# A change to a kernel

A Trainium2 kernel in raw Bass. Each change is traced through the code before it is run; then its result is given, and at the end why.

## The inputs

From the reference program:

~~~python
kernel_name = 'mk_gnn_preln_d4_gnn_r8_5c631a'
~~~

The reference program's inputs, by name, type and shape:

~~~text
x: float32 [12500, 64]
src: int32 [200000]
dst: int32 [200000]
edge_attr_64: float32 [200000, 64]
edge_weight: float32 [200000]
edge_weight_n2: float32 [200000]
L0_gnn_msg_W1: float32 [192, 64]
L0_gnn_msg_b1: float32 [64]
L0_gnn_msg_W2: float32 [64, 64]
L0_gnn_msg_b2: float32 [64]
L0_gnn_upd_W1: float32 [128, 64]
L0_gnn_upd_b1: float32 [64]
L0_gnn_upd_W2: float32 [64, 64]
L0_gnn_upd_b2: float32 [64]
L1_gnn_W: float32 [64, 64]
L1_gnn_b: float32 [64]
L1_gnn_deg_coeff: float32 [2]
L1_gnn_coeff_param: float32 [3]
L1_gnn_scale_param: float32 [1]
L2_gnn_W1_l: float32 [64, 64]
L2_gnn_b1_l: float32 [64]
L2_gnn_W1_r: float32 [64, 64]
L2_gnn_W2_l: float32 [64, 64]
L2_gnn_b2_l: float32 [64]
L2_gnn_W2_r: float32 [64, 64]
L3_gnn_attn_w: float32 [128, 1]
L3_gnn_lin_w: float32 [64, 128]
L3_gnn_lin_b: float32 [64]
~~~

## The kernel

This version passes the check below. Parts that the changes do not touch are left out, as marked.

~~~python
from contextlib import ExitStack
import concourse.bass as bass
from concourse import mybir
P = 128
D = 64
TPC = 8
CE = P * TPC
U = 4
GT = 10
NEG = -1.0e30
BIG = 1.0e30
TOP = 96
SB = 256
TG = 30
GE = P * TG
KF = 5
# ... lines 17 to 26 left out
        self.sem, self.before = sem, 0
    def at(self, g):
        return self.before + g + 1
def gnn_kernel(nc, a, out):
# ... lines 31 to 34 left out
    NPAD = NT * P
# ... lines 36 to 40 left out
    NGR = -(-E // GE)
    NSB = -(-N // SB)
    TWICE_G = NGR * GE - E
    assert NGR % 2 and NSB % 2 and NSB // 2 == 24 and E >= GE
    with ExitStack() as ctx:
        def sb(name, shape, dt=F32):
            return ctx.enter_context(nc.sbuf_tensor(name, shape, dt))
        def sem(name):
            return ctx.enter_context(nc.semaphore(name))
# ... lines 50 to 64 left out
        X = sb("X", [P, NT, D])
# ... lines 66 to 85 left out
        before_j = sb("before_j", [TG, TG], BF16)
# ... lines 87 to 107 left out
        ps = ctx.enter_context(nc.psum_tensor("ps", [P, 8, 512], F32))
# ... lines 109 to 126 left out
        with nc.Block() as block:
# ... lines 128 to 161 left out
            def _(pool):
                pool.memset(ident[:], 0.0).then_inc(s_i, 1)
                pool.memset(lower[:], 1.0).then_inc(s_i, 1)
                pool.iota(iota_f[:], [[1, P]], base=0, channel_multiplier=0, allow_small_or_imprecise_dtypes=True).then_inc(s_i, 1)
                pool.iota(trash[:], [[1, 1]], base=N, channel_multiplier=1, allow_small_or_imprecise_dtypes=True).then_inc(s_i, 1)
                pool.wait_ge(s_i, 4)
                pool.affine_select(out=ident[:], in_=ident[:], compare_op=ALU.not_equal, fill=1.0, base=0,
                                   pattern=[[-1, P]], channel_multiplier=1).then_inc(s_i, 1)
                pool.affine_select(out=lower[:], in_=lower[:], compare_op=ALU.is_gt, fill=0.0, base=0,
# ... lines 171 to 173 left out
                pool.memset(before_j[:], 1.0).then_inc(s_i, 1)
                pool.memset(ones30[:], 1.0).then_inc(s_i, 1)
                pool.iota(iota256[:], [[1, SB]], base=1, channel_multiplier=0, allow_small_or_imprecise_dtypes=True).then_inc(s_i, 1)
                pool.iota(iota_p1[:], [[P, 2]], base=1, channel_multiplier=1, allow_small_or_imprecise_dtypes=True).then_inc(s_i, 1)
                pool.wait_ge(s_i, 12)
                pool.affine_select(out=upper[:], in_=upper[:], compare_op=ALU.is_gt, fill=0.0, base=0,
                                   pattern=[[1, P]], channel_multiplier=-1).then_inc(s_i, 1)
                pool.affine_select(out=before_j[:], in_=before_j[:], compare_op=ALU.is_gt, fill=0.0, base=0,
# ... lines 182 to 212 left out
        def tiles_of(b, n, lo, hi):
            return ps[:, b, 0:n * SPAN].rearrange("p (t m) -> p t m", m=SPAN)[:, :, lo:hi]
# ... lines 215 to 229 left out
        def phase(name, take, plan, rows):
            with ExitStack() as scratch:
                used = []
                def pair(n, shape):
                    return [scratch.enter_context(nc.sbuf_tensor(f"{name}_{n}{k}", shape, F32)) for k in range(2)]
# ... lines 235 to 243 left out
                def done(ins, step):
                    if step not in steps:
                        steps[step] = Step(sem("node_" + step))
                    if step not in used:
                        used.append(step)
                    ins.then_inc(steps[step].sem, 1)
                def after(eng, step, g, back=0):
                    if step not in steps:
                        steps[step] = Step(sem("node_" + step))
                    if not (isinstance(g, int) and g < back):
                        eng.wait_ge(steps[step].sem, steps[step].at(g - back))
                def rows_left(eng, k, s, turn):
                    if not (isinstance(turn, int) and turn < 2):
                        eng.wait_ge(out_sem[k][s], outs[k] + (turn - 1) * 16)
                def store(k):
                    table, buf, cols, step, _ = rows[k]
                    def f(sp, g, s, turn):
                        after(sp, step, g)
                        hold(sp)
                        with nc.allow_non_contiguous_dma("a column of scores"):
                            sp.dma_start(node_rows(table, g), group_of(T, g) if buf == "T" else src_of[buf][s][:, :, 0:cols]).then_inc(out_sem[k][s], 16)
# ... lines 265 to 280 left out
                def v_mean(dve, g, s, turn):
                    after(dve, "mean", g)
                    for b, t0, n in parts:
                        ins = dve.tensor_tensor(tN[s][:, t0:t0 + n, :], tiles_of(FIRST + b, n, 0, D),
                                                each(rdeg[:, bass.ds(g * GT + t0, n)], n), ALU.mult)
# ... lines 286 to 289 left out
                    if take == "sage1":
                        after(dve, "hi", g, 2)
# ... lines 292 to 296 left out
                def v_soft(dve, g, s, turn):
# ... lines 298 to 304 left out
                    for b, t0, n in parts:
                        ins = dve.tensor_tensor(tN[s][:, t0:t0 + n, :], tiles_of(FIRST + b, n, 0, D), each(st[s][:, 1, t0:t0 + n], n), ALU.mult)
# ... lines 307 to 311 left out
                def v_xc(dve, g, s, turn):
# ... lines 313 to 317 left out
                    done(dve.tensor_scalar(st[s][:, 1, :], st[s][:, 0, :], 1.0 / D, None, ALU.mult), "avg")
# ... lines 319 to 323 left out
                def v_h(dve, g, s, turn):
# ... lines 325 to 327 left out
                    done(dve.scalar_tensor_tensor(hN[s][:, :, 0:D], xc[s][:], 0.0, each(st[s][:, 4, :]), ALU.max, ALU.mult), "h")
# ... lines 329 to 333 left out
                def v_rest(dve, g, s, turn):
                    after(dve, "hi", g)
# ... lines 336 to 354 left out
                def v_wh(dve, g, s, turn):
# ... lines 356 to 362 left out
                    dve.scalar_tensor_tensor(group_of(X, g), rN[s][:, :, 0:D], coef[:, 12:13], group_of(X, g), ALU.mult, ALU.add)
# ... lines 364 to 386 left out
                def a_hi(act, g, s, turn):
                    after(act, "row" if take == "msg" else "h", g)
                    hold(act)
                    done(act.activation(piece(g, 0), whole(s), ACT.Copy), "hi")
# ... lines 391 to 446 left out
                def p_own(pe, g, s, turn):
                    after(pe, "hT", g)
                    if take == "msg":
                        after(pe, "pre", g, -2 if not isinstance(g, int) or g + 2 < NG else -(NG - 1 - g))
# ... lines 451 to 465 left out
                def groups(eng, plan):
                    def iteration(i, k, hi):
                        for lag, f in plan:
                            s = k - lag
                            if s < hi and not (isinstance(i, int) and i * 2 + s < 0):
# ... lines 471 to 476 left out
                    for k in range(2, 2 + max(lag for lag, _ in plan)):
# ... lines 478 to 481 left out
                def _(sp):
                    if sync_plan:
                        groups(sp, sync_plan)
# ... lines 485 to 488 left out
                def _(dve):
# ... lines 490 to 492 left out
                    groups(dve, [(lag, made["v_" + f]) for lag, f in plan["v"]])
                ones[0] += total_ones[0]
                @block.scalar
                def _(act):
                    if plan["a"]:
                        groups(act, [(lag, made["a_" + f]) for lag, f in plan["a"]])
                @block.tensor
                def _(pe):
                    if ones[0]:
                        pe.wait_ge(s_ones, ones[0])
                    groups(pe, [(lag, made["p_" + f]) for lag, f in plan["p"]])
# ... lines 504 to 539 left out
        def edge_pass(name, stages, src_table, cols, bufs, programs, rows_user, oh_user="sums", win_user="pre",
                      last_stage="acc", win_table=None, wcols=0, edges=False, oht=F32):
            with ExitStack() as scope:
                S = {n: scope.enter_context(nc.semaphore(f"{name}_{n}")) for n in stages.split()}
                loaded = [scope.enter_context(nc.semaphore(f"{name}_loaded{k}")) for k in range(2)]
                def buf(n, shape, dt=F32, k=2):
                    return [scope.enter_context(nc.sbuf_tensor(f"{name}_{n}{i}", shape, dt)) for i in range(k)]
# ... lines 547 to 565 left out
                with nc.Fori(0, rounds) as r:
                    def at(c, back=0):
                        return c + (1 + U - back)
                    def chunks(eng, *stages):
                        def iteration(i, k, lo, hi):
                            for lag, body in stages:
                                s = k - lag
                                if lo <= s < hi:
                                    body((i * U) + s, s % U, i + (s // U + 1), isinstance(i, int) and i * U + s == C - 1)
# ... lines 575 to 579 left out
                        for k in range(U + max(lag for lag, _ in stages)):
# ... lines 581 to 586 left out
                    def run(eng, key):
                        chunks(eng, *[(lag, lambda c, h, turn, last, f=f: f(K, eng, c, h, turn)) for lag, f in programs[key]])
# ... lines 589 to 597 left out
                    with nc.Block() as block:
                        if load_inc:
                            @block.sync
                            def _(sp):
                                def body(c, h, turn, last):
                                    b = h % 2
                                    if win_table is not None:
                                        first = sp.value_load(base_i[0:1, bass.ds(c, 1)], min_val=0, max_val=N)
                                        sp.wait_ge(S[win_user], at(c, 2))
                                        hold(sp)
                                        with nc.allow_non_contiguous_dma("a window's column"):
                                            sp.dma_start(B["win"][b][:], win_table[bass.ds(first, P), 0:wcols]).then_inc(loaded[b], 16)
                                    if edges:
                                        sp.wait_ge(S["edge_turned"], at(c, 2))
                                        hold(sp)
                                        lo = E - CE if last else c * CE
                                        rows = a["edge_attr_64"][bass.ds(lo, CE), :].rearrange("(p j) d -> p j d", j=TPC)
                                        sp.dma_start(B["edge"][b][:], rows).then_inc(loaded[b], 16)
                                chunks(sp, (0, body))
# ... lines 617 to 684 left out
        def msg_dve_split(K, dve, c, h, turn):
            S, B, at, b = K["S"], K["B"], K["at"], h % 2
            hi, mid, lo = (B["winp"][b][:, k * D:(k + 1) * D] for k in range(3))
            K["wait_loads"](dve, h, turn)
            dve.wait_ge(S["pre"], at(c, 2))
            dve.tensor_copy(hi, B["win"][b][:]).then_inc(S["wp_hi"], 1)
            dve.wait_ge(S["wp_hi"], at(c))
            dve.tensor_tensor(B["wrest"][b][:], B["win"][b][:], hi, ALU.subtract).then_inc(S["wp_rest"], 1)
# ... lines 693 to 741 left out
        def group_setup():
            with ExitStack() as scope:
                def buf(n, shape, dt=F32):
                    return scope.enter_context(nc.sbuf_tensor("g_" + n, shape, dt))
# ... lines 746 to 749 left out
                hi = buf("hi", [P, NGR])
                in_, made, cut, turned, saved, plus, weighed = (scope.enter_context(nc.semaphore("g_" + n))
                                                          for n in ("in", "made", "cut", "turned", "saved", "plus", "weighed"))
                with nc.Block() as block:
# ... lines 754 to 764 left out
                    def _(pool):
                        pool.wait_ge(made, 4)
                        for t, fill in ((blk, -1.0), (dst, float(N))):
                            pool.affine_select(out=t[:, NGR - 1, :], in_=t[:, NGR - 1, :], compare_op=ALU.is_gt, fill=fill,
                                               base=1 - TWICE_G, pattern=[[1, TG]], channel_multiplier=TG).then_inc(cut, 1)
                    @block.vector
                    def _(dve):
                        dve.wait_ge(in_, 128)
                        dve.tensor_scalar(ew2[:], ew2[:], coef[:, 0:1], coef[:, 1:2], ALU.mult, ALU.add)
                        dve.drain()
                        dve.scalar_tensor_tensor(soft_p[:], ew2[:], -1.0, ew2[:], ALU.mult, ALU.min).then_inc(plus, 1)
# ... lines 776 to 778 left out
                        dve.tensor_scalar(part[:], src[:], 1.0 / SB, 0.5 / SB - 0.5, ALU.mult, ALU.add).then_inc(made, 1)
# ... lines 780 to 782 left out
                        dve.scalar_tensor_tensor(part[:], blk[:], -float(SB), src[:], ALU.mult, ALU.add)
                        dve.tensor_copy(recs[:, :, 0, :], blk[:]).then_inc(made, 1)
                        dve.drain()
                        dve.tensor_scalar(recs[:, :, 1, :], part[:], 1.0, None, ALU.add).then_inc(made, 1)
                        dve.wait_ge(made, 6)
                        dve.tensor_reduce(lo_hi[:, 0, :], dst[:], AX, ALU.min)
                        dve.tensor_reduce(lo_hi[:, 1, :], dst[:], AX, ALU.max).then_inc(made, 1)
                        dve.tensor_tensor(part[:], src[:], dst[:], ALU.not_equal)
                        dve.wait_ge(plus, 3)
                        dve.scalar_tensor_tensor(ew2[:], ew2[:], 0.0, soft_p[:], ALU.max, ALU.add)
                        dve.drain()
                        dve.tensor_tensor(ew[:], ew[:], ew2[:], ALU.mult)
                        dve.drain()
                        dve.tensor_tensor(ew[:], ew[:], part[:], ALU.mult).then_inc(weighed, 1)
                        dve.wait_ge(weighed, 1)
                        dve.tensor_copy(recs[:, :, 2, :], ew[:]).then_inc(weighed, 1)
                        dve.drain()
                        dve.tensor_tensor(ew[:], ew[:], recs[:, :, 2, :], ALU.subtract)
                        dve.drain()
                        dve.tensor_copy(recs[:, :, 3, :], ew[:]).then_inc(weighed, 1)
                        dve.drain()
                        dve.tensor_tensor(recs[:, :, 4, :], ew[:], recs[:, :, 3, :], ALU.subtract).then_inc(weighed, 1)
                        dve.wait_ge(turned, 1)
                        dve.tensor_reduce(ends[:, 0:1], ps[0:NGR, 0, 0:P], AX, ALU.min)
                        dve.tensor_reduce(ends[:, 1:2], ps[0:NGR, 1, 0:P], AX, ALU.max).then_inc(made, 1)
                        dve.wait_ge(turned, 2)
                        dve.tensor_copy(gbase0[:], ps[:, 2, 0:NGR])
                        dve.tensor_copy(gbase[:], ps[:, 2, 0:NGR])
                        dve.tensor_copy(hi[:], ps[:, 3, 0:NGR])
                        dve.tensor_scalar(lim[:], iota_f[:, 0:NT // 2], float(SB), None, ALU.mult)
                        dve.drain()
                        dve.tensor_copy(gbase_i[:], gbase[0:1, :])
                        dve.tensor_tensor(hi[:], hi[:], gbase0[:], ALU.subtract)
                        dve.drain()
                        dve.tensor_reduce(gstate[:, 0:1], hi[:], AX, ALU.max)
                        dve.drain()
                        dve.tensor_scalar(lim[:], lim[:], gstate[:, 0:1], None, ALU.is_le)
                        dve.drain()
                        dve.tensor_reduce(gstate[:, 1:2], lim[:], AX, ALU.add)
                        dve.drain()
                    @block.scalar
                    def _(act):
                        act.wait_ge(plus, 1)
                        act.activation(soft_p[:], soft_p[:], ACT.Exp).then_inc(plus, 1)
                        act.wait_ge(plus, 2)
                        act.activation(soft_p[:], soft_p[:], ACT.Ln, bias=small[:, 1:2]).then_inc(plus, 1)
                    @block.tensor
                    def _(pe):
                        pe.wait_ge(made, 7)
                        for k in range(2):
                            ins = pe.transpose(ps[0:NGR, k, 0:P], lo_hi[:, k, :], ident[:])
                        ins.then_inc(turned, 1)
                        pe.wait_ge(made, 8)
                        for k in range(2):
                            ins = pe.matmul(ps[:, 2 + k, 0:NGR], bc(ends[:, k:k + 1], [NGR, P]), ident[0:NGR, 0:NGR], start=True, stop=True)
                        ins.then_inc(turned, 1)
                with nc.Block() as block:
                    @block.sync
                    def _(sp):
                        for s in (in_, made, cut, turned, saved, plus, weighed):
                            sp.sem_clear(s)
        def need(eng, sem, value):
            if not (isinstance(value, int) and value <= 0):
                eng.wait_ge(sem, value)
        def build_slots(name, groups, depth, final):
            with ExitStack() as scope:
                S = {n: scope.enter_context(nc.semaphore(f"{name}_{n}")) for n in
                     "iota oh fields tot tots carry cnt most prod rank dlo off inside late slot ohslot routed base ids turned rows".split()}
                loaded = [scope.enter_context(nc.semaphore(f"{name}_loaded{k}")) for k in range(depth)]
                left = [scope.enter_context(nc.semaphore(f"{name}_left{k}")) for k in range(depth)]
                def buf(n, shape, dt=F32, k=depth):
                    return [scope.enter_context(nc.sbuf_tensor(f"{name}_{n}{i}", shape, dt)) for i in range(k)]
                iota_s, iota_slot = buf("iota_s", [P, NSB, TG], BF16, 1)[0], buf("iota_slot", [P, P, TG], BF16, 1)[0]
                recb, recf = buf("recb", [P, KF, TG], BF16), buf("recf", [P, TG])
                oh, carry, totS = buf("oh", [P, NSB, TG], BF16), buf("carry", [TG, NSB, TG], BF16), buf("totS", [TG, NSB], BF16)
                prod, t = buf("prod", [P, NSB, TG]), buf("t", [P, 4, TG])
                dlo, slot = buf("dlo", [P, TG], BF16), buf("slot", [P, TG], BF16)
                fields, ohslot = buf("fields", [P, KF, NSB, TG], BF16), buf("ohslot", [P, P, TG], BF16)
                cols, ids, rows = buf("cols", [P, 3, NSB]), buf("ids", [P, 2 * NSB], BF16), buf("rows", [2 * NSB, P], BF16)
                flat = lambda v: v.rearrange("p s j -> p (s j)")
                over_j = lambda v, n: v.rearrange("p (s o) -> p s o", o=1).broadcast_to([v.shape[0], n, TG])
                over_s = lambda v, n: v.rearrange("p (o j) -> p o j", o=1).broadcast_to([v.shape[0], n, TG])
# ... lines 865 to 901 stand in the diff
                    sp.dma_start(pair_rows[:, 1, bass.ds(g * P, P)], rows[b][NSB:2 * NSB, :]).then_inc(left[b], 16)
                    sp.dma_start(dcol[bass.ds(g, 1)].rearrange("o p n -> p (o n)"), cols[b][:, 1, :]).then_inc(left[b], 16)
                    sp.dma_start(scol[:, bass.ds(g * NSB, NSB)], cols[b][:, 0, :]).then_inc(left[b], 16)
                    sp.dma_start(bcol[:, bass.ds(g * NSB, NSB)], cols[b][:, 2, :]).then_inc(left[b], 16)
                def dve_body(dve, g, b, turn):
                    dve.wait_ge(S["cnt"], at(g, depth))
                    dve.wait_ge(loaded[b], (turn + 1) * 32)
                    dve.tensor_tensor(oh[b][:], iota_s[:], over_s(recb[b][:, 0, :], NSB), ALU.is_equal).then_inc(S["oh"], 1)
                    dve.tensor_scalar(dlo[b][:], recf[b][:], gbase[:, bass.ds(g, 1)], -1.0, ALU.subtract, ALU.subtract).then_inc(S["dlo"], 1)
                    dve.tensor_scalar(t[b][:, 0, :], recf[b][:], gbase[:, bass.ds(g, 1)], SB / 2 - 0.5, ALU.subtract, ALU.subtract).then_inc(S["off"], 1)
                    dve.wait_ge(S["routed"], at(g, depth))
                    dve.wait_ge(S["oh"], at(g))
# ... lines 914 to 924 stand in the diff
                    dve.tensor_tensor(flat(prod[b][:]).rearrange("p (k n) -> p k n", n=NB), ps[:, 1:4, 0:NB], flat(oh[b][:]).rearrange("p (k n) -> p k n", n=NB),
                                      ALU.mult).then_inc(S["prod"], 1)
                    dve.tensor_tensor(cmax[:], cmax[:], ps[:, 7, 256:256 + NSB], ALU.max).then_inc(S["most"], 1)
                    dve.wait_ge(S["prod"], at(g))
                    dve.tensor_reduce(t[b][:, 2, :], prod[b][:].rearrange("p s j -> p j s"), AX, ALU.add).then_inc(S["rank"], 1)
                    dve.wait_ge(S["rank"], at(g))
                    dve.tensor_scalar(t[b][:, 3, :], t[b][:, 2, :], gstate[:, 2:3], -1.0, ALU.subtract, ALU.subtract).then_inc(S["late"], 1)
                    dve.wait_ge(S["late"], at(g))
                    dve.wait_ge(S["inside"], at(g))
                    dve.scalar_tensor_tensor(slot[b][:], t[b][:, 1, :], float(SB // 2) ** 2, t[b][:, 3, :], ALU.is_lt, ALU.mult).then_inc(S["slot"], 1)
# ... lines 935 to 942 stand in the diff
                    act.wait_ge(S["carry"], at(g, depth))
                    act.activation(totS[b][:], ps[0:TG, 0, 0:NSB], ACT.Copy).then_inc(S["tots"], 1)
# ... lines 945 to 954 stand in the diff
                    pe.wait_ge(S["tots"], at(g, 1))
                    for j in range(TG):
                        ins = pe.matmul(ps[0:TG, 0, 0:NSB], select[:, TG - 1 - j:2 * TG - 1 - j], oh[b][:, :, j], start=(j == 0), stop=(j == TG - 1))
                    ins.then_inc(S["tot"], 1)
                    pe.wait_ge(S["most"], at(g, 1))
                    for k in range(3):
                        pe.matmul(ps[:, 1 + k, 0:NB], upper[:], flat(oh[b][:])[:, k * NB:(k + 1) * NB], start=True, stop=False)
                    pe.wait_ge(S["carry"], at(g))
# ... lines 963 to 971 stand in the diff
                def pe_turn(pe, g, b, turn):
                    pe.wait_ge(S["ids"], at(g))
                    pe.wait_ge(S["rows"], at(g, 1))
                    hold(pe)
                    pe.transpose(ps[0:2 * NSB, 6, 0:P // 2].bitcast(BF16), ids[b][:], ident_b[:]).then_inc(S["turned"], 1)
# ... lines 977 to 983 stand in the diff
                            else:
                                sp.wait_ge(left[k], groups * 96 + 96)
                        hold(sp)
                    @block.gpsimd
                    def _(pool):
                        pool.iota(iota_s[:], [[1, NSB], [0, TG]], base=0, channel_multiplier=0, allow_small_or_imprecise_dtypes=True).then_inc(S["iota"], 1)
                        pool.iota(iota_slot[:], [[1, P], [0, TG]], base=1, channel_multiplier=0, allow_small_or_imprecise_dtypes=True).then_inc(S["iota"], 1)
                    @block.vector
                    def _(dve):
                        for s in S.values():
                            dve.sem_inc(s, depth)
# ... lines 995 to 1010 stand in the diff
                        for s in [*S.values(), *loaded, *left, s_held]:
                            sp.sem_clear(s)
        def slot_rounds(dve):
            dve.tensor_reduce(gstate[:, 3:4], cmax[:], AX, ALU.max)
            dve.drain()
            dve.tensor_scalar(gstate[:, 3:4], gstate[:, 3:4], -1.0, None, ALU.add)
            dve.drain()
            dve.tensor_scalar(cmax[:, 0:TG], iota_f[:, 0:TG], float(P), gstate[:, 3:4], ALU.mult, ALU.is_le)
            dve.drain()
            dve.tensor_reduce(gstate[:, 4:5], cmax[:, 0:TG], AX, ALU.add)
            dve.drain()
            dve.tensor_tensor(gstate[:, 5:6], gstate[:, 4:5], gstate[:, 1:2], ALU.mult)
            dve.drain()
            dve.tensor_scalar(gstate[:, 6:7], gstate[:, 5:6], 1.5, float(NGR - 1), ALU.is_gt, ALU.mult)
            dve.drain()
            dve.tensor_scalar(gstate[:, 6:7], gstate[:, 6:7], 1.0, None, ALU.add)
            dve.tensor_copy(rounds2_i[:], gstate[0:1, 5:6])
            dve.drain()
            dve.tensor_copy(rebuild_i[:], gstate[0:1, 6:7])
            dve.drain()
        def next_slots(dve):
            r, wrap, w, last = (gstate[:, k:k + 1] for k in (7, 8, 9, 10))
            dve.tensor_scalar(r, r, 1.0, None, ALU.add)
            dve.drain()
            dve.tensor_tensor(wrap, r, gstate[:, 4:5], ALU.is_ge)
            dve.tensor_tensor(last, r, gstate[:, 4:5], ALU.is_lt)
            dve.drain()
            dve.tensor_tensor(r, r, last, ALU.mult)
            dve.tensor_tensor(w, w, wrap, ALU.add)
            dve.drain()
            dve.tensor_tensor(last, w, gstate[:, 1:2], ALU.is_lt)
            dve.drain()
            dve.tensor_tensor(w, w, last, ALU.mult)
            dve.tensor_scalar(gstate[:, 2:3], r, float(P), None, ALU.mult)
            dve.drain()
            dve.tensor_scalar(gstate[:, 11:12], w, float(SB), None, ALU.mult)
            dve.drain()
            dve.tensor_scalar(gbase[:], gbase0[:], gstate[:, 11:12], float(N), ALU.add, ALU.min)
            dve.drain()
            dve.tensor_copy(gbase_i[:], gbase[0:1, :])
            dve.drain()
        def run_steps(eng, n, iterations, tail, stages):
            def step(i, k, hi):
                for lag, f in stages:
                    s = k - lag
                    if s >= hi:
                        continue
                    if s >= 0:
                        f(eng, i, s)
                    elif not (isinstance(i, int) and i == 0):
                        f(eng, i - 1, s + n)
            for k in range(n):
                step(0, k, n)
            with eng.Fori(1, iterations) as i:
                for k in range(n):
                    step(i, k, n)
            for k in range(tail + max(lag for lag, _ in stages)):
                step(iterations, k, tail)
        STEPS, BATCH, RING = NSB // 2 + 1, 5, 5
        QS = -(-NGR // PC)
        W65 = D + 1
        WIN = NGR * 2 * 3 * W65
        def att_slots():
            with ExitStack() as scope:
                S = {n: scope.enter_context(nc.semaphore(f"att_{n}")) for n in
                     "block ohT ohs gathered taken prod dot guard recip sim pos neg weight v hi rest mid lo summed red added".split()}
                rows_in = [scope.enter_context(nc.semaphore(f"att_rows_in{k}")) for k in range(4)]
                win_in = [scope.enter_context(nc.semaphore(f"att_win_in{k}")) for k in range(QS)]
                cols_in = scope.enter_context(nc.semaphore("att_cols_in"))
                rounds = nc.values_load(rounds2_i[0:1, 0:1], min_val=1, max_val=NT * TG)
                rebuild = nc.values_load(rebuild_i[0:1, 0:1], min_val=1, max_val=NGR)
                def flow(eng, *stages):
                    run_steps(eng, 2 * QS, NSB // 2, QS, stages)
                def place(i, s):
                    return i * 2 + s // QS, s % QS, i * (2 * QS) + s, min(PC, NGR - PC * (s % QS))
                with nc.Fori(0, rounds) as r:
                    with ExitStack() as inner:
                        def buf(n, shape, dt=F32, k=2):
                            return [inner.enter_context(nc.sbuf_tensor(f"att_{n}{i}", shape, dt)) for i in range(k)]
                        near = acc[:, 0:WIN // 2].bitcast(BF16).rearrange("p (g h k d) -> p g h k d", g=NGR, h=2, k=3)
                        left = acc[:, WIN // 2:NPAD]
                        RW = 2 * PC * P
                        rows = [left[:, k * (RW // 2):(k + 1) * (RW // 2)].bitcast(BF16).rearrange("p (f n) -> p f n", f=2) for k in range(2)]
                        rows += [t[:] for t in buf("rows", [P, 2, PC * P], BF16)]
                        prod = left[:, RW:RW + PC * W65].rearrange("p (c d) -> p c d", d=W65)
                        srcs = keep[:, 0:NGR * NSB].rearrange("p (g s) -> p g s", s=NSB)
                        base = keep[:, NGR * NSB:2 * NGR * NSB].rearrange("p (g s) -> p g s", s=NSB)
# ... lines 1098 to 1102 left out
                        def sp_load(sp, i, s):
# ... lines 1104 to 1107 left out
                            if isinstance(i, int) and i == 0 and s < QS:
# ... lines 1109 to 1111 left out
                        def act_block(act, b, k):
# ... lines 1113 to 1119 left out
                            act.activation(own[k][:, 1, :], base[:, :, one].rearrange("p g o -> p (g o)"), ACT.Copy, scale=coef[:, 10:11])
                            act.activation(own[k][:, 2, :], base[:, :, one].rearrange("p g o -> p (g o)"), ACT.Copy, scale=coef[:, 11:12]).then_inc(S["block"], 1)
                        def act_next(act, i, s):
                            b, q, n, m = place(i, s)
                            if q == QS // 2 and not (isinstance(i, int) and i * 2 + s // QS == NSB - 1):
# ... lines 1125 to 1130 left out
                        def act_hi(act, i, s):
# ... lines 1132 to 1134 left out
                            act.activation(Vp[s % 4][:, 0:m, 0:D], V[s % 2][:, 0:m, :], ACT.Copy).then_inc(S["hi"], 1)
# ... lines 1136 to 1139 left out
                        def dve_v(dve, i, s):
# ... lines 1141 to 1144 left out
                            dve.tensor_tensor(V[s % 2][:, 0:m, :], C_[s % 4][:, 0:m, 0:D], w, ALU.mult).then_inc(S["v"], 1)
                        def dve_rest(dve, i, s):
                            b, q, n, m = place(i, s)
                            dve.wait_ge(S["hi"], n + 1)
# ... lines 1149 to 1162 left out
                        def dve_weight(dve, i, s):
# ... lines 1164 to 1167 left out
                            dve.tensor_tensor(prod[:, 0:m, :], ps[:, s % 2, 0:m * W65].rearrange("p (c d) -> p c d", d=W65), C_[s % 4][:, 0:m, :], ALU.mult).then_inc(S["prod"], 1)
# ... lines 1169 to 1179 left out
                            dve.tensor_tensor(t[:, 3, 0:m], t[:, 1, 0:m], t[:, 2, 0:m], ALU.mult).then_inc(S["sim"], 1)
                            dve.wait_ge(S["sim"], n + 1)
                            dve.scalar_tensor_tensor(t[:, 4, 0:m], t[:, 3, 0:m], 0.0, mine[:, 1, :], ALU.max, ALU.mult).then_inc(S["pos"], 1)
                            dve.scalar_tensor_tensor(t[:, 5, 0:m], t[:, 3, 0:m], 0.0, mine[:, 2, :], ALU.min, ALU.mult).then_inc(S["neg"], 1)
# ... lines 1184 to 1196 left out
                        def pe_gather(pe, i, s):
# ... lines 1198 to 1200 left out
                            if isinstance(i, int) and i == 0 and s < QS:
# ... lines 1202 to 1224 left out
                        with nc.Block() as block:
                            @block.sync
                            def _(sp):
                                sp.dma_start(keep[:, 0:NGR * NSB], scol[:]).then_inc(cols_in, 16)
                                sp.dma_start(keep[:, NGR * NSB:2 * NGR * NSB], bcol[:]).then_inc(cols_in, 16)
                                with nc.allow_non_contiguous_dma("rows for every partition"):
                                    flow(sp, (0, sp_load))
                            @block.vector
                            def _(dve):
                                flow(dve, (0, dve_turned), (3, dve_lo), (1, dve_weight), (1, dve_v), (2, dve_rest), (6, dve_add))
# ... lines 1235 to 1250 left out
        def slot_sums(name):
            with ExitStack() as scope:
# ... lines 1253 to 1257 left out
                def flow(eng, *stages):
                    run_steps(eng, 2 * STEPS, NGR // 2, STEPS, stages)
# ... lines 1260 to 1262 left out
                with nc.Fori(0, rounds) as r:
                    with ExitStack() as inner:
                        def buf(n, shape, dt=F32, k=2):
                            return [inner.enter_context(nc.sbuf_tensor(f"{name}_{n}{i}", shape, dt)) for i in range(k)]
# ... lines 1267 to 1343 left out
                        def pe_turn(pe, i, s):
# ... lines 1345 to 1353 left out
                        with nc.Block() as block:
                            @block.sync
                            def _(sp):
                                with nc.allow_non_contiguous_dma("rows for every partition"):
# ... lines 1358 to 1367 left out
                            def _(pe):
                                flow(pe, (0, pe_gather), (2, pe_sum), (16, pe_turn))
# ... lines 1370 to 1422 left out
        def soft_dve_top(K, dve, c, h, turn):
# ... lines 1424 to 1439 left out
            dve.scalar_tensor_tensor(q[:, 5:7], q[:, 3:5], 0.01, q[:, 3:5], ALU.mult, ALU.max).then_inc(S["l"], 1)
# ... lines 1441 to 1445 left out
        def soft_dve_score(K, dve, c, h, turn):
# ... lines 1447 to 1453 left out
            dve.scalar_tensor_tensor(e[:, 1], e[:, 0], 0.01, e[:, 0], ALU.mult, ALU.max).then_inc(S["e2"], 1)
# ... lines 1455 to 1458 left out
        def soft_dve_msg(K, dve, c, h, turn):
# ... lines 1460 to 1462 left out
            dve.tensor_tensor(B["msg"][b][:], B["G"][h][:, :, 0:D + 1], wide(B["e"][b][:, 4], D + 1), ALU.mult).then_inc(S["msg"], 1)
        def soft_dve_add(K, dve, c, h, turn):
# ... lines 1465 to 1469 left out
            dve.tensor_tensor(w, w, ps[0:D + 1, 5, b * P:(b + 1) * P], ALU.mult).then_inc(S["scaled"], 1)
# ... lines 1471 to 1491 left out
        with nc.Block() as block:
# ... lines 1493 to 1501 left out
            def _(dve):
# ... lines 1503 to 1509 left out
                dve.scalar_tensor_tensor(coef[:, 7:8], coef[:, 6:7], -1.0, coef[:, 6:7], ALU.mult, ALU.min).then_inc(c_v, 1)
# ... lines 1511 to 1519 left out
                dve.tensor_scalar(coef[:, 10:13], coef[:, 10:13], coef[:, 9:10], coef[:, 6:7], ALU.mult, ALU.mult).then_inc(c_v, 1)
# ... lines 1521 to 1540 left out
                dve.tensor_scalar(lim, iota_f[:, 0:NT], float(P), None, ALU.mult).then_inc(c_v, 1)
# ... lines 1542 to 1580 left out
        phase("after_msg", "msg", {"v": [(4, "rest"), (2, "xc"), (1, "z"), (2, "var"), (2, "h"), (3, "wh"), (1, "x_msg"), (3, "norm2"), (4, "lo")],
                                   "a": [(2, "square"), (2, "std"), (0, "sums"), (2, "hT"), (1, "zT"), (4, "mid"), (3, "wh_square"), (3, "norm"), (3, "hi")],
# ... lines 1583 to 1585 left out
        phase("after_att", "prop", {"v": [(1, "xc"), (1, "var"), (2, "rest"), (2, "own"), (1, "h"), (2, "lo")],
                                    "a": [(1, "square"), (1, "std"), (2, "mid"), (1, "hi"), (1, "hT")],
# ... lines 1588 to 1590 left out
        phase("after_sage1", "sage1", {"v": [(1, "mean"), (2, "rest"), (2, "own"), (2, "lo")], "a": [(0, "sums"), (1, "hi"), (2, "mid"), (1, "hT")],
# ... lines 1592 to 1642 left out
~~~

## The check

Each version is built for the chip and then run in the instruction-level simulator with its race detector on. The run must end, and the outputs must be finite and agree with the reference within bounds. A version can fail by a data race, a semaphore race, a deadlock, NaN or inf, wrong values, a read of memory that it has not written, or a refusal by the build. The simulator fills memory that was never written with NaN and refuses most reads of bytes that still belong to an earlier tile. The race detector takes semaphore waits and drains, with what follows from them, as order. Queue order serves between TensorE's matmuls and transposes, except in the row-tile case below; on another engine it does not order a compute instruction's write after an earlier compute instruction's read, whatever the distance. It also counts as data races, when nothing orders them, two engines on one PSUM bank and 32-partition quadrant, reads included; two matmuls from different row tiles of one tiling mode into one bank and quadrant; and two Pool instructions in which different Q7 cores both read or both write the same 16 partitions, the cores being counted from each operand's start partition. A wait on an engine's compute instruction covers its earlier compute instructions. Most reads of SBUF or PSUM bytes last written under another tensor's name are refused, padding included.

## Change 1, to the kernel above

~~~diff
--- before.py
+++ after.py
@@ -865,37 +865,32 @@
                 NB = NSB * TG // 3
                 def at(g, back=0):
                     return g + (1 + depth - back)
-                def every(eng, body, late=None):
+                def every(eng, *stages):
                     if not isinstance(groups, int):
                         with eng.Fori(0, groups) as i:
-                            body(eng, i, 0, i)
-                            if late:
-                                late(eng, i, 0, i)
+                            for lag, f in sorted(stages, key=lambda stage: stage[0]):
+                                f(eng, i, 0, i)
                         return
-                    def turn(i, k):
-                        body(eng, i * depth + k, k, i)
-                        if late and not (isinstance(i, int) and i == 0 and k == 0):
-                            if k:
-                                late(eng, i * depth + k - 1, k - 1, i)
-                            else:
-                                late(eng, i * depth - 1, depth - 1, i - 1)
+                    def step(i, k, hi):
+                        for lag, f in stages:
+                            s = k - lag
+                            if s < hi and not (isinstance(i, int) and i * depth + s < 0):
+                                f(eng, i * depth + s, s % depth, i + s // depth)
                     for k in range(depth):
-                        turn(0, k)
+                        step(0, k, depth)
                     with eng.Fori(1, groups // depth) as i:
                         for k in range(depth):
-                            turn(i, k)
-                    for k in range(groups % depth):
-                        turn(groups // depth, k)
-                    if late:
-                        k = (groups - 1) % depth
-                        late(eng, groups - 1, k, (groups - 1) // depth)
+                            step(i, k, depth)
+                    for k in range(groups % depth + max(lag for lag, _ in stages)):
+                        step(groups // depth, k, groups % depth)
                 def sp_body(sp, g, b, turn):
-                    sp.wait_ge(S["ohslot"], at(g, depth))
+                    sp.wait_ge(S["fields"], at(g, depth))
                     hold(sp)
                     sp.dma_start(recb[b][:].rearrange("p k j -> p (k j)"), rec_b[bass.ds(g, 1)].rearrange("o p n -> p (o n)")).then_inc(loaded[b], 16)
                     sp.dma_start(recf[b][:], rec_f[bass.ds(g, 1)].rearrange("o p n -> p (o n)")).then_inc(loaded[b], 16)
                 def sp_store(sp, g, b, turn):
                     sp.wait_ge(S["rows"], at(g))
+                    sp.wait_ge(S["base"], at(g))
                     hold(sp)
                     sp.dma_start(srow[bass.ds(g, 1)].rearrange("o (s n) -> (o s) n", n=P), rows[b][0:NSB, :]).then_inc(left[b], 16)
                     sp.dma_start(pair_rows[:, 0, bass.ds(g * P, P)], rows[b][0:NSB, :]).then_inc(left[b], 16)
@@ -914,11 +909,11 @@
                     dve.tensor_tensor(fields[b][:, 0], oh[b][:], over_s(recb[b][:, 1, :], NSB), ALU.mult)
                     dve.wait_ge(S["dlo"], at(g))
                     dve.tensor_tensor(fields[b][:, 1], oh[b][:], over_s(dlo[b][:], NSB), ALU.mult)
+                    dve.wait_ge(S["tots"], at(g))
+                    dve.tensor_tensor(carry[b][:], over_j(totS[b][:], NSB), over_s(before_j[:], NSB), ALU.mult).then_inc(S["carry"], 1)
                     for k in range(2, KF):
                         ins = dve.tensor_tensor(fields[b][:, k], oh[b][:], over_s(recb[b][:, k, :], NSB), ALU.mult)
                     ins.then_inc(S["fields"], 1)
-                    dve.wait_ge(S["tots"], at(g))
-                    dve.tensor_tensor(carry[b][:], over_j(totS[b][:], NSB), over_s(before_j[:], NSB), ALU.mult).then_inc(S["carry"], 1)
                     dve.wait_ge(S["off"], at(g))
                     dve.tensor_tensor(t[b][:, 1, :], t[b][:, 0, :], t[b][:, 0, :], ALU.mult).then_inc(S["inside"], 1)
                     dve.wait_ge(S["cnt"], at(g))
@@ -935,8 +930,7 @@
                     dve.wait_ge(S["slot"], at(g))
                     dve.tensor_tensor(ohslot[b][:], iota_slot[:], over_s(slot[b][:], P), ALU.is_equal).then_inc(S["ohslot"], 1)
                 def dve_weight(dve, g, b, turn):
-                    dve.wait_ge(S["routed"], at(g))
-                    dve.wait_ge(left[b], turn * 96 + 96)
+                    dve.wait_ge(S["ids"], at(g))
                     dve.tensor_reduce(cols[b][:, 2, :], ps[:, 4 + b, 2 * NSB:5 * NSB].rearrange("p (k s) -> p s k", s=NSB), AX, ALU.add).then_inc(S["base"], 1)
                 def act_body(act, g, b, turn):
                     act.wait_ge(S["tot"], at(g))
@@ -945,10 +939,11 @@
                 def act_store(act, g, b, turn):
                     act.wait_ge(S["routed"], at(g))
                     act.wait_ge(left[b], turn * 96 + 96)
-                    act.wait_ge(S["base"], at(g))
                     act.activation(cols[b][:, 0:2, :].rearrange("p k s -> p (k s)"), ps[:, 4 + b, 0:2 * NSB], ACT.Copy)
                     act.activation(ids[b][:], ps[:, 4 + b, 0:2 * NSB], ACT.Copy).then_inc(S["ids"], 1)
+                def act_rows(act, g, b, turn):
                     act.wait_ge(S["turned"], at(g))
+                    act.wait_ge(left[b], turn * 96 + 96)
                     act.activation(rows[b][:], ps[0:2 * NSB, 6, 0:P // 2].bitcast(BF16), ACT.Copy).then_inc(S["rows"], 1)
                 def pe_body(pe, g, b, turn):
                     pe.wait_ge(S["oh"], at(g))
@@ -963,9 +958,11 @@
                     for k in range(3):
                         pe.matmul(ps[:, 1 + k, 0:NB], ones30[:], flat(carry[b][:])[:, k * NB:(k + 1) * NB], start=False, stop=True)
                     pe.matmul(ps[:, 7, 256:256 + NSB], ones30[:], totS[b][:], start=True, stop=True).then_inc(S["cnt"], 1)
+                def pe_route(pe, g, b, turn):
                     pe.wait_ge(S["ohslot"], at(g))
                     pe.wait_ge(S["fields"], at(g))
                     pe.wait_ge(S["ids"], at(g, depth))
+                    pe.wait_ge(S["base"], at(g, depth))
                     for j in range(TG):
                         ins = pe.matmul(ps[:, 4 + b, 0:KF * NSB], ohslot[b][:, :, j], fields[b][:, :, :, j], start=(j == 0), stop=(j == TG - 1))
                     ins.then_inc(S["routed"], 1)
@@ -977,7 +974,7 @@
                 with nc.Block() as block:
                     @block.sync
                     def _(sp):
-                        every(sp, sp_body, sp_store)
+                        every(sp, (0, sp_body), (2, sp_store))
                         for k in range(depth):
                             if isinstance(groups, int):
                                 sp.wait_ge(left[k], 96 + 96 * ((groups - k + depth - 1) // depth))
@@ -995,16 +992,16 @@
                         for s in left:
                             dve.sem_inc(s, 96)
                         dve.wait_ge(S["iota"], depth + 2)
-                        every(dve, dve_body, dve_weight)
+                        every(dve, (2, dve_weight), (0, dve_body))
                         dve.drain()
                         if final:
                             slot_rounds(dve)
                     @block.scalar
                     def _(act):
-                        every(act, act_body, act_store)
+                        every(act, (0, act_body), (2, act_rows), (1, act_store))
                     @block.tensor
                     def _(pe):
-                        every(pe, pe_body, pe_turn)
+                        every(pe, (0, pe_body), (2, pe_turn), (1, pe_route))
                 with nc.Block() as block:
                     @block.sync
                     def _(sp):
~~~

### Trace

1. The diff, hunk by hunk.
- `every`: takes `(lag, f)` stages; static `groups` runs group `i*depth+k-lag`, slot `s % depth`, turn `i + s // depth`; dynamic `groups` sorts by lag.
- `sp_body`: waits `fields` instead of `ohslot` at `at(g, depth)` before loading `recb[b]`, `recf[b]`.
- `sp_store`: adds a wait on `base`.
- `dve_body`: the `carry` product moves ahead of `fields[2:5]`.
- `dve_weight`: waits `ids` at(g) instead of `routed` and `left[b]`; reads bank `4+b`, writes `cols[b][:,2]`.
- `act_store` loses its `base` wait; `act_rows` is split off with waits on `turned` and `left[b]`.
- `pe_route` is split from `pe_body`, with a new wait on `base` at(g, depth).
- Lags: SP body 0, store 2; DVE weight 2, body 0; ACT body 0, rows 2, store 1; PE body 0, turn 2, route 1.

2. Semaphore arithmetic. Every `S` is preloaded with `depth` and `left` with 96. `at(g)` = g+1+depth means group g is done; `at(g, depth)` means group g-depth is done. The calls of `build_slots` are left out. Banks 4+b must stay below bank 6 (`pe_turn`), so depth is at most 2; depth 2 is traced, and the dynamic branch uses b=0.

3. The schedule, depth 2, step n = 2i+k.
- SP: body(n), store(n-2).
- DVE: weight(n-2), body(n).
- ACT: body(n), rows(n-2), store(n-1).
- PE: body(n), turn(n-2), route(n-1).
At i=1, k=0, lag 2: s=-2, g=0, b=0, turn=1-1=0. Lag 1: s=-1, g=1, b=1, turn 0. Both equal g%2 and g//2. `NGR` is odd, so the tail has hi=1 and k=0,1,2. With G=groups: k=0 runs body(G-1), lag-1 G-2, lag-2 G-3; k=1 runs lag-1 G-1, lag-2 G-2; k=2 runs lag-2 G-1. Each stage covers each group once.

4. Does the new order close a cycle? Step n, taking steps before n as complete:
- SP body(n) needs fields(n-2), from step n-2.
- DVE weight(n-2) needs ids(n-2), from ACT store in step n-1.
- DVE body(n) needs cnt(n-2), loaded, routed(n-2) (PE step n-1), then tots(n) and cnt(n).
- PE body(n) needs oh(n), tots(n-1), most(n-1), carry(n). ACT body(n) needs tot(n), carry(n-2). The chain oh, tot, tots, carry, cnt runs forward, and each body is first or second in its step.
- PE turn(n-2) needs ids(n-2) and rows(n-3), both step n-1. ACT rows(n-2) needs turned(n-2) and `left[b]` at turn*96+96, the stores of n-4, issued in step n-2.
- PE route(n-1) needs ohslot(n-1), fields(n-1), ids(n-3), base(n-3); weight(n-3) ran in step n-1.
- ACT store(n-1) needs routed(n-1) and the stores of n-3. SP store(n-3) sits in step n-1, needing rows(n-3) and base(n-3), both step n-1.
- SP store(n-2) needs rows(n-2), base(n-2) of this step, neither of which waits on it.
In the dynamic branch ACT runs body, store, rows; PE body, route, turn; DVE body, weight; SP body, store. That is the data order within one group, so neither form deadlocks.

5. Can the load of group g overwrite `recb[b]`/`recf[b]` while g-2 still reads them? Readers are the `oh`, `dlo`, `off` instructions and the `fields` products. `fields[b][:, 4]` is the last and carries `ins.then_inc(S["fields"], 1)`; a wait on it covers DVE's earlier instructions. After it only `t`, `oh`, `slot`, PSUM are read. The weaker wait suffices for the buffers.

6. The same wait against `loaded[b]`. DVE passes `loaded[b] >= (turn+1)*32` before it increments `fields` for that group, so increments for g cannot join the count for g-2. The count stays unambiguous.

7. Bank 4+b has three users. PE route(g) writes; ACT reads after `routed` at(g); DVE reads after `ids` at(g), which sits on ACT's second activation and covers the first. The Trainium skill, "PSUM — Partial Sum Buffer", states that two engines on one bank and quadrant collide even when both read; here the reads are serial, ACT then DVE. The next write, route(g+2), waits `ids` and `base` at(g+2, 2), i.e. group g. Previously `ids` implied `base`; the new `base` wait replaces that implication.

8. `cols[b]`. ACT writes `[:, 0:2]` after `left[b] >= turn*96+96`; six DMAs of 16 make 96 per group, so the stores of g-2 have landed. DVE writes `[:, 2]` after ids(g), which follows that same ACT wait, so the dropped `left` wait is inherited. The stores read `cols`: rows(g) is later on ACT than store(g) and covers `[:, 0:2]`; `sp.wait_ge(S["base"], at(g))` covers `[:, 2]`.

9. `left[b]` as a count. For g=2, turn 1, both ACT waits ask for 192 = 96 + stores of group 0. The stores of group 2 are issued only after rows(2), which follows both waits in ACT's stream. No other increment can meet them, and the final `sp.wait_ge(left[k], ...)` is unchanged in meaning.

10. `ids[b]` is written in store(g) and read by turn(g-2). PE step g holds turn(g-2); route(g) comes in step g+1, and ACT waits routed(g), which covers PE's earlier transpose. In the dynamic branch turn(g-1) precedes route(g) likewise. Bank 6: turn(g) waits rows(g-1), rows(g) waits turned(g). `rows[b]` is written after `left[b]`. All three are ordered.

11. Buffers now read one step later by route(g): `fields[b]`, `ohslot[b]`. DVE body(g+2) waits `S["routed"]` at(g+2, 2) before writing either. `oh[b]` is read only in `pe_body`, guarded by `cnt` at(g, depth). `hold` and the start of `pe_body` are left out or unchanged.

12. The moved `carry` write. Earlier readers are PE's `ones30` matmuls of g-2, covered by the opening `cnt` wait. `totS[b]` is read after `tots` at(g); its rewrite waits `carry` at(g, depth) on ACT and, for PE's read, tot(g) follows cnt(g-2) on PE. Its neighbours `fields[b][:, 1]` and `fields[b][:, 2]` touch other bytes. All SBUF inputs start at partition 0.

13. Banks 0–3 and 7. Bank 0: PE waits tots(g-1). Banks 1–3 and 7: PE waits most(g-1), which follows the `prod` read on DVE. Accumulation groups in banks 1–3 open and close inside `pe_body`; route and turn fall outside it and use banks 4, 5, 6. The matmul group in bank 4+b stays contiguous with `start=(j == 0)`.

14. End of block. `dve.drain()` follows the last weight; the last SP store waits rows and base, and the final `sp.wait_ge(left[k], ...)` waits for the stores' DMAs, so every increment precedes the block end and the clears. No buffer is added.

15. Weighing. No step reached a fault. The riskiest new accesses are DVE's read of bank 4+b and write of `cols[b][:, 2]` in `dve_weight`, closed by `dve.wait_ge(S["ids"], at(g))` and `pe.wait_ge(S["base"], at(g, depth))`, and the earlier load, closed by the `fields` wait. The residual doubt is the unprinted `depth`, `hold` and call sites. The version is expected to pass.

Verdict before the run: it passes the check (chance of passing: 85 in 100).

### Result

The version passed the check.

## Why change 1 passed

A near version failed with a data race:

~~~text
PsumBankConflict: PSUM bank conflict (core 0): DVE READ(ps) and the earlier Activation READ(ps) both use PSUM bank 4, partitions 0-31, and nothing orders them: the earlier instruction is Activation instruction #59 and engine DVE is only synchronized with Activation instructions through #57.
Prior Instruction I-1608 : ACT Activation out=[dt.bfloat16@slots_ids0_set:[[98, 128], [1, 98]]] in=[dt.float32@ps_set+2048:[[4096, 128], [1, 98]], 0, 1, 0] func=ActivationFunctionType.Copy  update:S[slots_ids]++1
[cut]
~~~

From that version to this one:

~~~diff
--- before.py
+++ after.py
@@ -931,6 +931,5 @@
                     dve.tensor_tensor(ohslot[b][:], iota_slot[:], over_s(slot[b][:], P), ALU.is_equal).then_inc(S["ohslot"], 1)
                 def dve_weight(dve, g, b, turn):
-                    dve.wait_ge(S["routed"], at(g))
-                    dve.wait_ge(left[b], turn * 96 + 96)
+                    dve.wait_ge(S["ids"], at(g))
                     dve.tensor_reduce(cols[b][:, 2, :], ps[:, 4 + b, 2 * NSB:5 * NSB].rearrange("p (k s) -> p s k", s=NSB), AX, ALU.add).then_inc(S["base"], 1)
                 def act_body(act, g, b, turn):
~~~

The tightest place is PSUM bank `4 + b`, read by both `act_store` and `dve_weight`. The Trainium skill, "PSUM — Partial Sum Buffer", states that two engines on one bank and quadrant collide, reads against reads included; the message applies the same rule. In the original kernel `act.wait_ge(S["base"], at(g))` put the DVE read first. The change removes that wait and reverses the order with `dve.wait_ge(S["ids"], at(g))`: `ids` is incremented by the second activation of `act_store` and covers the first. It also inherits ACT's waits on `routed` and `left[b]`, which guard the read of the bank and the write of `cols[b][:, 2, :]`. `pe.wait_ge(S["base"], at(g, depth))` holds the next write of the bank.

The near version kept the waits on `routed` and `left[b]` in `dve_weight`. They order DVE after PE and the stores, not after ACT's reads of that group. The message names I-1608, the copy into `slots_ids0_set`, 98 = 2·`NSB` columns (`NSB` is odd with `NSB // 2 == 24`, so 49), from bank 4: Activation #59, with DVE synchronized only through #57. The DVE read is likely the `tensor_reduce` of `dve_weight`; its line is cut. It covers columns 98 to 244 against ACT's 0 to 97, disjoint but in one bank. The pass is a simulator result; the chip was not run.

The trace in hindsight. The forecast was right. Step 7 decided it: it named the two readers of bank `4 + b` and closed the pair with the wait on `ids`, the line the near version lacks. Step 8 closed the dropped `left[b]` wait through the same line. The run refuted no step, but the code shows two slips that leave the verdict standing. Step 11 says `oh[b]` is read only in `pe_body`; DVE's `fields` and `prod` products read it too, and for these the wait on `prod` in DVE's own body of g-2, not `cnt`, orders the rewrite. Step 5's list of what is read after `fields` leaves out `prod`, `cmax`, `gstate` and `iota_slot`. Step 2 inferred a depth of at most 2 from the bank numbers because the calls of `build_slots` are left out, and steps 3 to 12 rest on that inference; steps 4 and 11 also rest on the unprinted `hold`. The pass settles, for the simulator, the doubts of step 15 about `depth`, `hold` and the call sites.

To carry over. When a pipeline change removes or moves a wait between two engines that read one PSUM bank and quadrant, find the semaphore that now orders the two reads; a shared wait on the matmul that wrote the bank does not, even for disjoint columns.
